# A change to a kernel

A Trainium2 kernel in Tile for eight cores. Each change is traced through the code before it is run; then its result is given, and at the end why.

## The reference

~~~python
import numpy as np
import jax
import jax.numpy as jnp
def _softmax(x, axis=-1):
    return jax.nn.softmax(x, axis=axis)
def _gelu(x):
    return jax.nn.gelu(x, approximate=True)
def _silu(x):
    return jax.nn.silu(x)
def _sigmoid(x):
    return jax.nn.sigmoid(x)
def _layernorm(x, axis=-1, eps=1e-05):
    m = jnp.mean(x, axis=axis, keepdims=True)
    v = jnp.var(x, axis=axis, keepdims=True)
    return (x - m) / jnp.sqrt(v + eps)
def _scatter_add(tgt, idx, src, axis=0):
    return tgt.at[idx].add(src)
def _segment_sum(src, seg, n):
    return jax.ops.segment_sum(src, seg, n)
kernel_name = 'mk_macaron_d1_jaxref_r4_0c7779'
def setup_float32(seed: int=0):
    np.random.seed(seed)
    _w = jnp.asarray
    def _L0_attn_setup():
        import math
        import jax, jax.numpy as jnp
        import numpy as np
        D_MODEL = 256
        N_HEADS = 16
        D_K = D_MODEL // N_HEADS
        D_C = 64
        B, S = (2, 512)
        key = jax.random.key(0)
        ks = jax.random.split(key, 7)
        sd = lambda fan_in: 1.0 / math.sqrt(fan_in)
        return {'x': jax.random.normal(ks[0], (B, S, D_MODEL), dtype=jnp.float32), 'W_dq': jax.random.uniform(ks[1], (D_MODEL, D_C), minval=-sd(D_MODEL), maxval=sd(D_MODEL), dtype=jnp.float32), 'W_uq': jax.random.uniform(ks[2], (D_C, N_HEADS * D_K), minval=-sd(D_C), maxval=sd(D_C), dtype=jnp.float32), 'W_dkv': jax.random.uniform(ks[3], (D_MODEL, D_C), minval=-sd(D_MODEL), maxval=sd(D_MODEL), dtype=jnp.float32), 'W_uk': jax.random.uniform(ks[4], (D_C, N_HEADS * D_K), minval=-sd(D_C), maxval=sd(D_C), dtype=jnp.float32), 'W_uv': jax.random.uniform(ks[5], (D_C, N_HEADS * D_K), minval=-sd(D_C), maxval=sd(D_C), dtype=jnp.float32), 'W_o': jax.random.uniform(ks[6], (N_HEADS * D_K, D_MODEL), minval=-sd(N_HEADS * D_K), maxval=sd(N_HEADS * D_K), dtype=jnp.float32)}
    _L0_attn_in = _L0_attn_setup()
    def _L0_ffn_setup():
        import jax, jax.numpy as jnp
        import numpy as np
        E = 8
        K = 2
        S = 1
        THRESHOLD = 0.7
        NORM_TOPK = True
        H = 256
        F = 256
        B, SEQ = (2, 256)
        key = jax.random.key(0)
        k1, k2, k3, k4, k5 = jax.random.split(key, 5)
        hidden_states = jax.random.normal(k1, (B, SEQ, H), jnp.float32)
        gate_weight = jax.random.normal(k2, (E, H), jnp.float32) * 0.02
        gate_up_proj = jax.random.normal(k3, (E, 2 * F, H), jnp.float32) * 0.02
        down_proj = jax.random.normal(k4, (E, H, F), jnp.float32) * 0.02
        sim = jax.random.uniform(k5, (E, E), jnp.float32)
        sim = (sim + sim.T) / 2.0
        sim = sim.at[jnp.arange(E), jnp.arange(E)].set(1.0)
        return {'hidden_states': hidden_states, 'gate_weight': gate_weight, 'gate_up_proj': gate_up_proj, 'down_proj': down_proj, 'similarity_matrix': sim}
    _L0_ffn_in = _L0_ffn_setup()
    _d = {'L0_attn_x': _L0_attn_in['x'], 'L0_attn_W_dq': _L0_attn_in['W_dq'], 'L0_attn_W_uq': _L0_attn_in['W_uq'], 'L0_attn_W_dkv': _L0_attn_in['W_dkv'], 'L0_attn_W_uk': _L0_attn_in['W_uk'], 'L0_attn_W_uv': _L0_attn_in['W_uv'], 'L0_attn_W_o': _L0_attn_in['W_o'], 'L0_ffn_gate_weight': _L0_ffn_in['gate_weight'], 'L0_ffn_gate_up_proj': _L0_ffn_in['gate_up_proj'], 'L0_ffn_down_proj': _L0_ffn_in['down_proj'], 'L0_ffn_similarity_matrix': _L0_ffn_in['similarity_matrix']}
    _x0 = _d['L0_attn_x']
    _d['L0_attn_x'] = jax.random.normal(jax.random.fold_in(jax.random.key(0), 1), (4, 1024, 256), dtype=_x0.dtype)
    del _x0
    return _d
def reference_float32(L0_attn_x, L0_attn_W_dq, L0_attn_W_uq, L0_attn_W_dkv, L0_attn_W_uk, L0_attn_W_uv, L0_attn_W_o, L0_ffn_gate_weight, L0_ffn_gate_up_proj, L0_ffn_down_proj, L0_ffn_similarity_matrix):
    def _L0_attn_ref(x, W_dq, W_uq, W_dkv, W_uk, W_uv, W_o):
        import math
        import jax, jax.numpy as jnp
        import numpy as np
        D_MODEL = 256
        N_HEADS = 16
        D_K = D_MODEL // N_HEADS
        D_C = 64
        B, S = (2, 512)
        Bx, Sx, _ = x.shape
        c_q = x @ W_dq
        Q = (c_q @ W_uq).reshape(Bx, Sx, N_HEADS, D_K)
        c_kv = x @ W_dkv
        K = (c_kv @ W_uk).reshape(Bx, Sx, N_HEADS, D_K)
        V = (c_kv @ W_uv).reshape(Bx, Sx, N_HEADS, D_K)
        scores = jnp.einsum('bqhd,bkhd->bhqk', Q, K) / math.sqrt(D_K)
        causal = jnp.tril(jnp.ones((Sx, Sx), dtype=bool))
        scores = jnp.where(causal, scores, -jnp.inf)
        attn = jax.nn.softmax(scores, axis=-1)
        out = jnp.einsum('bhqk,bkhd->bqhd', attn, V).reshape(Bx, Sx, N_HEADS * D_K)
        return out @ W_o
    def _L0_ffn_ref(hidden_states, gate_weight, gate_up_proj, down_proj, similarity_matrix):
        import jax, jax.numpy as jnp
        import numpy as np
        E = 8
        K = 2
        S = 1
        THRESHOLD = 0.7
        NORM_TOPK = True
        H = 256
        F = 256
        B, SEQ = (2, 256)
        b, s, h = hidden_states.shape
        x = hidden_states.reshape(-1, h)
        N = x.shape[0]
        logits = x @ gate_weight.T
        probs = jax.nn.softmax(logits.astype(jnp.float32), axis=-1)
        top_w, top_i = jax.lax.top_k(probs, K)
        if NORM_TOPK:
            top_w = top_w / jnp.clip(jnp.sum(top_w, -1, keepdims=True), 1e-12)
        primary_mask = jnp.zeros((E,), bool).at[top_i[:, :S].reshape(-1)].set(True)
        sim = jnp.where(primary_mask[None, :], similarity_matrix.astype(jnp.float32), -jnp.inf)
        best_j = jnp.argmax(sim, axis=-1)
        best_sim = jnp.max(sim, axis=-1)
        ids = jnp.arange(E)
        expert_map = jnp.where(~primary_mask & (best_sim >= THRESHOLD), best_j, ids)
        rerouted = expert_map[top_i]
        rows = jnp.arange(N)[:, None]
        dense = jnp.zeros((N, E), top_w.dtype).at[rows, rerouted].add(top_w)
        fw, fi = jax.lax.top_k(dense, K)
        combine = jnp.zeros((N, E), fw.dtype).at[rows, fi].add(jnp.where(fw > 0, fw, 0.0))
        gu = jnp.einsum('nh,efh->enf', x, gate_up_proj)
        g, u = jnp.split(gu, 2, axis=-1)
        hmid = jax.nn.silu(g) * u
        y = jnp.einsum('enf,ehf->enh', hmid, down_proj)
        out = jnp.einsum('ne,enh->nh', combine, y)
        return out.reshape(b, s, h)
    x = L0_attn_x
    x = x + 0.5 * _L0_ffn_ref(_layernorm(x, axis=-1), L0_ffn_gate_weight, L0_ffn_gate_up_proj, L0_ffn_down_proj, L0_ffn_similarity_matrix)
    x = x + _L0_attn_ref(_layernorm(x, axis=-1), L0_attn_W_dq, L0_attn_W_uq, L0_attn_W_dkv, L0_attn_W_uk, L0_attn_W_uv, L0_attn_W_o)
    x = x + 0.5 * _L0_ffn_ref(_layernorm(x, axis=-1), L0_ffn_gate_weight, L0_ffn_gate_up_proj, L0_ffn_down_proj, L0_ffn_similarity_matrix)
    return x
_drawn_inputs = setup_float32
def setup_float32(seed=0):
    import zlib
    import numpy as np
    out = dict(_drawn_inputs(seed))
    spreads = {}
    factors = {'L0_attn_W_dq': 8.0,
     'L0_attn_W_uq': 8.0,
     'L0_attn_W_dkv': 3.416,
     'L0_attn_W_uk': 8.0,
     'L0_attn_W_uv': 3.472,
     'L0_attn_W_o': 3.519,
     'L0_ffn_gate_weight': 5.39,
     'L0_ffn_gate_up_proj': 4.695,
     'L0_ffn_down_proj': 4.695}
    for name, (base, spread) in spreads.items():
        noise = np.random.default_rng([zlib.crc32(name.encode()), seed]).standard_normal(out[name].shape)
        drawn = base * np.exp(spread * noise) if base else spread * noise
        out[name] = jnp.asarray(drawn.astype(out[name].dtype))
    for name, factor in factors.items():
        out[name] = (out[name] * factor).astype(out[name].dtype)
    return out
def setup_inputs():
    return {k: jnp.asarray(v).astype(jnp.bfloat16) for k, v in setup_float32(0).items()}
def reference(**inputs):
    out = reference_float32(**{k: v.astype(jnp.float32) for k, v in inputs.items()})
    return jax.tree.map(lambda v: v.astype(jnp.bfloat16), out)
~~~

## The kernel

This version passes the check below.

~~~python
from collections import deque
import numpy as np
import concourse.bass as bass
from concourse import mybir
F16 = mybir.dt.float16
BF = mybir.dt.bfloat16
F32 = mybir.dt.float32
U32 = mybir.dt.uint32
ALU = mybir.AluOpType
ACT = mybir.ActivationFunctionType
AX = mybir.AxisListType
GROUPS = [list(range(8))]
BIG = 60000.0
def input_shard_spec():
    return {"L0_attn_x": (("core_a", "core_b"), None, None)}
class K:
    pass
def load_consts(k):
    nc, cp = k.nc, k.cp
    pid = nc.partition_id()
    k.par = pid % 2
    k.bat = pid // 2
    x = k.ins["L0_attn_x"]
    k.x = cp.tile([128, 4, 256], BF, name="x")
    xv = x[0].rearrange("(t a p q) d -> p a q t d", t=4, a=2, p=2, q=64)
    nc.sync.dma_start(out=k.x[0:64], in_=xv[bass.ds(k.par, 1), 0].squeeze(0))
    nc.scalar.dma_start(out=k.x[64:128], in_=xv[bass.ds(k.par, 1), 1].squeeze(0))
    cst = np.zeros((128, 681), np.float16)
    cst[:, 0:128] = np.eye(128)
    cst[:, 256:264] = np.arange(8)
    cst[16::32, 264] = 1.0
    for q in range(64):
        cst[q, 265 + q : 521 : 64] = 1.0
    for p in range(128):
        cst[p, 521 + 32 * (p // 32) + 16] = 1.0
        cst[p, 649 + p % 32] = 1.0
    cc = cp.tile([128, 681], F16, name="cst")
    nc.sync.dma_start(out=cc[:], in_=nc.inline_tensor(cst, name="c_cst")[:, :])
    k.id16 = cc[:, 0:128]
    k.sel = cc[:, 265:521]
    k.bm = cc[:, 521:649]
    k.seln = cc[:, 649:681]
    k.idb = cp.tile([128, 128], BF, name="idb")
    nc.vector.tensor_copy(k.idb[:], k.id16)
    k.mhalf = cp.tile([128, 4], F32, name="mhalf")
    nc.vector.memset(k.mhalf[:], -0.5)
    warm = cp.tile([128, 4], F32, name="warm")
    nc.scalar.activation(warm[:], k.mhalf[:], ACT.Silu)
    k.Vaug = cp.tile([128, 8, 16, 17], F16, name="Vaug")
    nc.vector.memset(k.Vaug[:, :, :, 16:17], 1.0)
    k.P = []
    for Tp in range(2):
        p = cp.tile([128, 2, 8, 4, 128], F16, name=f"P{Tp}")
        nc.vector.memset(p[:, :, 0, :, 0:64], 0.0)
        k.P.append(p)
    k.Qa = []
    for i in range(2):
        q = cp.tile([128, 4, 4, 4, 32], F16, name=f"Qa{i}")
        nc.gpsimd.memset(q[:], 0.0)
        k.Qa.append(q)
    k.Qb = []
    for i in range(2):
        q = cp.tile([128, 2, 4, 128], F16, name=f"Qb{i}")
        nc.vector.memset(q[:], 0.0)
        k.Qb.append(q)
    k.Wuk = cp.tile([64, 16, 32], BF, name="Wukp")
    k.Wuq = cp.tile([128, 16, 32], BF, name="Wuqp")
    nc.vector.memset(k.Wuk[:], 0.0)
    nc.vector.memset(k.Wuq[:], 0.0)
    k.zero = cp.tile([128, 512], F16, name="zero")
    nc.vector.memset(k.zero[:], 0.0)
    g, d = k.ins["L0_ffn_gate_up_proj"], k.ins["L0_ffn_down_proj"]
    gw = cp.tile([8, 256], BF, name="gw")
    nc.scalar.dma_start(out=gw[:], in_=k.ins["L0_ffn_gate_weight"][:, :])
    k.wg, k.wdn = [], []
    for e in range(0, 8, 2):
        wn = k.wp.tile([128, 2, 4, 256], BF, tag="wng", name="wng", bufs=4)
        nc.sync.dma_start(out=wn[:], in_=g[e : e + 2].rearrange("e (t p) h -> p e t h", p=128))
        k.wg += [wn[:, 0], wn[:, 1]]
    for e in range(0, 8, 4):
        wn = k.wp.tile([128, 4, 2, 256], BF, name="wnd", bufs=2)
        nc.sync.dma_start(out=wn[:], in_=d[e : e + 4].rearrange("e (t p) f -> p e t f", p=128))
        k.wdn += [wn[:, i] for i in range(4)]
    k.sim = cp.tile([8, 8], BF, name="sim")
    nc.sync.dma_start(out=k.sim[:], in_=k.ins["L0_ffn_similarity_matrix"][:, :])
    k.gw = gw
    k.wgT = cp.tile([128, 8, 2, 512], BF, name="wgT")
    k.wdT = cp.tile([128, 8, 2, 256], BF, name="wdT")
    k.cc = cc
    k.id32 = cp.tile([8, 8], F32, name="id32")
    nc.vector.tensor_copy(k.id32[:], k.id16[0:8, 0:8])
    k.iota8 = cp.tile([128, 8], F32, name="iota8")
    nc.vector.tensor_copy(k.iota8[:], cc[:, 256:264])
    k.kbias = cp.tile([128, 1], F32, name="kbias")
    nc.vector.tensor_copy(k.kbias[:], cc[:, 264:265])
    k.ones = cp.tile([128, 16], F16, name="ones")
    nc.vector.memset(k.ones[:], 1.0)
def gate_T(k):
    nc, cp = k.nc, k.cp
    mean = cp.tile([8, 1], F32, name="gmean")
    nc.vector.tensor_reduce(mean[:], k.gw[:], axis=AX.X, op=ALU.add)
    nc.vector.tensor_scalar(mean[:], mean[:], 1.0 / 256, None, ALU.mult)
    gc = cp.tile([8, 256], F32, name="gc")
    nc.vector.tensor_scalar(gc[:], k.gw[:], mean[:], None, ALU.subtract)
    gh = cp.tile([8, 2, 256], F16, name="gh")
    nc.vector.tensor_copy(gh[:, 0], gc[:])
    nc.vector.tensor_tensor(gh[:, 1], gc[:], gh[:, 0], ALU.subtract)
    k.gT = cp.tile([128, 2, 2, 8], F16, name="gT")
    gp = k.sm.tile([128, 2, 2, 8], F16, tag="sm", name="gp")
    for i in range(2):
        for hk in range(2):
            nc.tensor.transpose(gp[:, i, hk], gh[:, i, 128 * hk : 128 * hk + 128], k.id16[0:8, 0:8])
    nc.vector.tensor_copy(k.gT[:], gp[:])
def attn_consts(k):
    nc, cp = k.nc, k.cp
    m = np.zeros((2, 128, 1152), np.float16)
    q, kk = np.arange(64)[:, None], np.arange(128)[None, :]
    for p in range(2):
        one = np.where(kk > 64 * p + q, -BIG, 0.0).astype(np.float16)
        for h in range(2):
            m[p, :, 512 * h + 384 : 512 * h + 512] = np.tile(one[32 * h : 32 * h + 32], (4, 1))
        m[p, :, 1024:1152] = np.tile(one, (2, 1))
    mk = cp.tile([128, 1152], F16, name="mask")
    mt = nc.inline_tensor(m, name="c_mask")
    nc.sync.dma_start(out=mk[:], in_=mt[bass.ds(k.par, 1), :, :].squeeze(0))
    k.mrow = [mk[:, 512 * h : 512 * h + 512] for h in range(2)]
    k.maskq = mk[:, 1024:1152]
    k.Wd = cp.tile([128, 2, 128], BF, name="Wdc")
    nc.gpsimd.dma_start(out=k.Wd[:, :, 0:64], in_=k.ins["L0_attn_W_dkv"].rearrange("(t p) c -> p t c", p=128))
    nc.gpsimd.dma_start(out=k.Wd[:, :, 64:128], in_=k.ins["L0_attn_W_dq"].rearrange("(t p) c -> p t c", p=128))
    wuk = cp.tile([64, 256], BF, name="wuk")
    wuq = cp.tile([128, 256], BF, name="wuq")
    k.wuv = cp.tile([64, 256], BF, name="wuv")
    nc.sync.dma_start(out=wuk[:], in_=k.ins["L0_attn_W_uk"][:, :])
    nc.sync.dma_start(out=wuq[64:128, :], in_=k.ins["L0_attn_W_uq"][:, :])
    nc.sync.dma_start(out=k.wuv[:], in_=k.ins["L0_attn_W_uv"][:, :])
    k.wo = cp.tile([128, 2, 256], BF, name="wo")
    nc.sync.dma_start(out=k.wo[:], in_=k.ins["L0_attn_W_o"].rearrange("(t p) c -> p t c", p=128))
    nc.gpsimd.tensor_copy(k.Wuk[:, :, 0:16], wuk.rearrange("p (h d) -> p h d", d=16))
    nc.gpsimd.tensor_scalar(
        k.Wuq[64:128, :, 0:16], wuq[64:128, :].rearrange("p (h d) -> p h d", d=16), 0.25, 1.0, ALU.mult, ALU.mult
    )
def transpose_expert(k, e):
    nc = k.nc
    pg = k.mm.tile([128, 2, 512], BF, tag="mm", name="pg")
    for hk in range(2):
        for t in range(4):
            nc.tensor.transpose(pg[:, hk, 128 * t : 128 * t + 128], k.wg[e][:, t, 128 * hk : 128 * hk + 128], k.idb[:])
    if e % 3 == 2:
        nc.vector.tensor_copy(k.wgT[:, e], pg[:])
    else:
        nc.scalar.copy(k.wgT[:, e], pg[:])
def transpose_down(k, e):
    nc = k.nc
    pd = k.mm.tile([128, 2, 2, 256], BF, tag="mm", name="pd")
    for i in range(2):
        for fk in range(2):
            for t in range(2):
                nc.tensor.transpose(
                    pd[:, i, fk, 128 * t : 128 * t + 128], k.wdn[e + i][:, t, 128 * fk : 128 * fk + 128], k.idb[:]
                )
    nc.vector.tensor_copy(k.wdT[:, e : e + 2], pd[:])
class LN:
    def __init__(self, k, src, ts):
        nc, wp = k.nc, k.wp
        self.k = k
        mv = wp.tile([128, 2, 2], F32, name="mv", bufs=2)
        for i, t in enumerate(ts):
            st = wp.tile([128, 6], F32, name="st", bufs=2)
            nc.vector.bn_stats(st[:], src[:, t])
            nc.vector.bn_aggr(mv[:, i], st[:])
        rs = self.rs = wp.tile([128, 2], F32, name="rs", bufs=2)
        ve = wp.tile([128, 2], F32, name="ve", bufs=2)
        nc.vector.tensor_scalar(ve[:], mv[:, :, 1], 1e-5, None, ALU.add)
        nc.gpsimd.tensor_tensor(rs[:], ve[:], k.mhalf[:, 0:2], ALU.pow)
        self.xh = wp.tile([128, 2, 256], F16, name="xh", bufs=2)
        for i, t in enumerate(ts):
            nc.vector.tensor_scalar(
                self.xh[:, i], src[:, t], mv[:, i, 0:1], rs[:, i : i + 1], ALU.subtract, ALU.mult
            )
    def high(self):
        self.hi = transposed(self.k, self.xh, F16, "hT")
        return self
def transposed(k, xh, dt, name, bufs=2):
    nc = k.nc
    pt = k.sm.tile([128, 2, 256], dt, tag="sm", name="lnpt")
    xT = k.wp.tile([128, 2, 256], dt, name=name, bufs=bufs)
    for hk in range(2):
        for t in range(2):
            nc.tensor.transpose(
                pt[:, hk, 128 * t : 128 * t + 128],
                xh[:, t, 128 * hk : 128 * hk + 128],
                k.id16 if dt == F16 else k.idb[:],
            )
    nc.vector.tensor_copy(xT[:], pt[:])
    return xT
class Route:
    def __init__(self, k, src, ts, c, W, oh):
        self.k, self.src, self.ts, self.c, self.W, self.oh = k, src, ts, c, W, oh
    def split(self):
        k, nc, wp = self.k, self.k.nc, self.k.wp
        if self.src.dtype == BF:
            return
        t0, t1 = self.ts
        assert t1 > t0
        pair = self.src[:, t0 : t1 + 1 : t1 - t0]
        self.hl = wp.tile([128, 2, 2, 256], F16, name="hl", bufs=1)
        nc.gpsimd.tensor_copy(self.hl[:, 0], pair)
        nc.gpsimd.tensor_tensor(self.hl[:, 1], pair, self.hl[:, 0], ALU.subtract)
    def turn(self):
        k = self.k
        if self.src.dtype == BF:
            t0, t1 = self.ts
            self.xT = [transposed(k, self.src[:, t0 : t1 + 1 : t1 - t0], BF, "rT")]
        else:
            self.xT = [transposed(k, self.hl[:, i], F16, "rT") for i in range(2)]
    def choose(self):
        k, nc, wp, c, oh = self.k, self.k.nc, self.k.wp, self.c, self.oh
        lg = k.sm.tile([128, 2, 8], F32, tag="sm", name="lg")
        terms = [(x, i) for x in self.xT for i in range(2)]
        for t in range(2):
            n = 0
            for xT, i in terms:
                for hk in range(2):
                    nc.tensor.matmul(
                        lg[:, t],
                        lhsT=xT[:, hk, 128 * t : 128 * t + 128],
                        rhs=k.gT[:, i, hk],
                        start=n == 0,
                        stop=n == 2 * len(terms) - 1,
                    )
                    n += 1
        ls = wp.tile([128, 2, 8], F32, name="ls", bufs=2)
        nc.vector.tensor_copy(ls[:], lg[:])
        mx = self.mx = wp.tile([128, 2, 8], F32, name="mx8", bufs=2)
        ix = wp.tile([128, 2, 8], U32, name="ix8", bufs=2)
        for t in range(2):
            nc.vector.max(mx[:, t], ls[:, t])
        for t in range(2):
            nc.vector.max_index(ix[:, t], mx[:, t], ls[:, t])
        ixf = self.ixf = wp.tile([128, 2, 2], F32, name="ixf", bufs=2)
        nc.vector.tensor_copy(ixf[:], ix[:, :, 0:2])
        self.io = k.iota8.unsqueeze(1).to_broadcast([128, 2, 8])
        nc.vector.tensor_tensor(
            oh[:, 2 * c : 2 * c + 2], self.io, ixf[:, :, 0:1].to_broadcast([128, 2, 8]), ALU.is_equal
        )
    def weigh(self, rs, WT):
        k, nc, wp, c = self.k, self.k.nc, self.k.wp, self.c
        df = wp.tile([128, 2], F32, name="df", bufs=2)
        nc.gpsimd.tensor_tensor(df[:], self.mx[:, :, 1], self.mx[:, :, 0], ALU.subtract)
        nc.gpsimd.tensor_tensor(df[:], df[:], rs[:], ALU.mult)
        th = wp.tile([128, 2], F32, name="rth", bufs=2)
        nc.scalar.activation(th[:], df[:], ACT.Tanh, scale=0.5)
        oh2 = wp.tile([128, 2, 8], F32, name="oh2", bufs=2)
        nc.vector.tensor_tensor(oh2[:], self.io, self.ixf[:, :, 1:2].to_broadcast([128, 2, 8]), ALU.is_equal)
        w12 = wp.tile([128, 2, 2], F32, name="w12", bufs=2)
        nc.gpsimd.tensor_scalar(w12[:, :, 0], th[:], -1.0, 1.0, ALU.mult, ALU.add)
        nc.gpsimd.tensor_scalar(w12[:, :, 1], th[:], 1.0, None, ALU.add)
        dn = wp.tile([128, 2], F32, name="dn", bufs=2)
        nc.gpsimd.tensor_tensor(dn[:], w12[:, :, 0], w12[:, :, 1], ALU.add)
        nc.gpsimd.tensor_scalar(dn[:], dn[:], 1e-12, None, ALU.max)
        nc.vector.reciprocal(dn[:], dn[:])
        nc.gpsimd.tensor_tensor(w12[:], w12[:], dn.unsqueeze(2).to_broadcast([128, 2, 2]), ALU.mult)
        nc.gpsimd.tensor_tensor(oh2[:], oh2[:], w12[:, :, 1:2].to_broadcast([128, 2, 8]), ALU.mult)
        wa = wp.tile([128, 2, 8], F32, name="wa", bufs=2)
        nc.gpsimd.tensor_tensor(
            wa[:], self.oh[:, 2 * c : 2 * c + 2], w12[:, :, 0:1].to_broadcast([128, 2, 8]), ALU.mult
        )
        nc.gpsimd.tensor_tensor(self.W[:, 2 * c : 2 * c + 2], wa[:], oh2[:], ALU.add)
        pw = k.sm.tile([8, 2, 128], F16, tag="sm", name="pw")
        for t in range(2):
            nc.tensor.transpose(pw[:, t], self.W[:, 2 * c + t], k.id16)
        nc.vector.tensor_copy(WT[:, 256 * c : 256 * c + 256], pw.rearrange("p t q -> p (t q)"))
def primary_exchange(k, oh, name):
    nc, wp = k.nc, k.wp
    pc = k.sm.tile([16, 4, 8], F32, tag="sm", name="pc")
    nc.tensor.matmul(pc[:], lhsT=k.ones[:], rhs=oh[:], start=True, stop=True)
    cnt = wp.tile([16, 8], F32, name=name + "cnt")
    nc.vector.tensor_reduce(cnt[:], pc.rearrange("p t e -> p e t"), axis=AX.X, op=ALU.add)
    allc = wp.tile([16, 8, 8], F32, name=name + "allc")
    with k.tc.collective(replica_groups=GROUPS, shared_outs=[allc[:]], sems=1) as cc:
        inc = cc.remote_dma_broadcast_einops(allc[:], cnt[:], remote_sem=cc.sems[0], repeat="R p f -> S p R f")
        cc.wait_inc(cc.sems[0], inc, acquire=[allc[:]])
    tot = wp.tile([8, 8], F32, name=name + "tot")
    nc.vector.tensor_reduce(tot[:], allc[0:8].rearrange("p r e -> p e r"), axis=AX.X, op=ALU.add)
    prim = wp.tile([8, 8], F32, name=name + "prim")
    nc.gpsimd.tensor_scalar(prim[:], tot[:], 0.5, None, ALU.is_gt)
    pen = wp.tile([8, 8], F32, name=name + "pen")
    nc.gpsimd.tensor_scalar(pen[:], prim[:], -1.0, 1e30, ALU.add, ALU.mult)
    sm = wp.tile([8, 8], F32, name=name + "sm")
    nc.gpsimd.tensor_tensor(sm[:], k.sim[:], prim[:], ALU.mult)
    nc.gpsimd.tensor_tensor(sm[:], sm[:], pen[:], ALU.add)
    bm = wp.tile([8, 8], F32, name=name + "bm")
    bi = wp.tile([8, 8], U32, name=name + "bi")
    nc.vector.max(bm[:], sm[:])
    nc.vector.max_index(bi[:], bm[:], sm[:])
    bj = wp.tile([8, 1], F32, name=name + "bj")
    nc.gpsimd.tensor_copy(bj[:], bi[:, 0:1])
    pself = wp.tile([8, 8], F32, name=name + "pself")
    nc.gpsimd.tensor_tensor(pself[:], prim[:], k.id32[:], ALU.mult)
    own = wp.tile([8, 1], F32, name=name + "own")
    nc.vector.tensor_reduce(own[:], pself[:], axis=AX.X, op=ALU.add)
    cond = wp.tile([8, 1], F32, name=name + "cond")
    nc.gpsimd.tensor_scalar(cond[:], bm[:, 0:1], 0.7, None, ALU.is_ge)
    nown = wp.tile([8, 1], F32, name=name + "nown")
    nc.gpsimd.tensor_scalar(nown[:], own[:], -1.0, -1.0, ALU.add, ALU.mult)
    nc.gpsimd.tensor_tensor(cond[:], cond[:], nown[:], ALU.mult)
    mj = wp.tile([8, 8], F32, name=name + "mj")
    nc.vector.scalar_tensor_tensor(mj[:], k.iota8[0:8, :], bj[:, 0:1], k.id32[:], ALU.is_equal, ALU.subtract)
    nc.vector.scalar_tensor_tensor(mj[:], mj[:], cond[:, 0:1], k.id32[:], ALU.mult, ALU.add)
    mb = wp.tile([8, 8], F16, name=name + "mb")
    nc.vector.tensor_scalar(mb[:], mj[:], 0.25, None, ALU.mult)
    return mb
def moe_gu(k, xT, hu, e, silu):
    nc, wp = k.nc, k.wp
    p = [k.mm.tile([128, 512], F32, tag="mm", name=n) for n in ("g", "u")]
    for s, off in ((0, 0), (1, 256)):
        for fh in range(2):
            for hk in range(2):
                nc.tensor.matmul(
                    p[s][:, 256 * fh : 256 * fh + 256],
                    lhsT=k.wgT[:, e, hk, off + 128 * fh : off + 128 * fh + 128],
                    rhs=xT[:, hk, :],
                    start=hk == 0,
                    stop=hk == 1,
                )
    ho = hu[:, e].rearrange("p a b -> p (a b)")
    if silu:
        sg = wp.tile([128, 512], F32, name="th", bufs=3)
        nc.scalar.activation(sg[:], p[0][:], ACT.Silu)
        nc.vector.scalar_tensor_tensor(ho, sg[:], 2.0, p[1][:], ALU.mult, ALU.mult)
        return
    th = wp.tile([128, 512], F32, name="th", bufs=3)
    nc.scalar.activation(th[:], p[0][:], ACT.Tanh, scale=0.5)
    hg = wp.tile([128, 512], F32, name="hg", bufs=2)
    nc.vector.scalar_tensor_tensor(hg[:], th[:], 1.0, p[0][:], ALU.add, ALU.mult)
    nc.vector.tensor_tensor(ho, hg[:], p[1][:], ALU.mult)
def moe_wb(k, mb, WT, c):
    nc, wp = k.nc, k.wp
    wb = wp.tile([128, 8, 256], F16, name="wb", bufs=2)
    for q in range(4):
        pb = k.mm.tile([128, 2, 256], F32, tag="mm", name="pb")
        for i in range(2):
            nc.tensor.matmul(
                pb[:, i], lhsT=mb[:, 2 * q + i : 2 * q + i + 1].to_broadcast([8, 128]), rhs=WT[:, 256 * c : 256 * c + 256], start=True, stop=True
            )
        nc.scalar.copy(wb[:, 2 * q : 2 * q + 2], pb[:])
    return wb
def moe_hw(k, hu, wb, on_pool):
    nc, wp = k.nc, k.wp
    hw = [None] * 8
    for e in sorted(range(8), key=lambda e: e not in on_pool):
        hw[e] = wp.tile([128, 2, 256], F16, name=f"hw{e}", bufs=1)
        eng = nc.gpsimd if e in on_pool else nc.vector
        eng.tensor_tensor(hw[e][:], hu[:, e], wb[:, e].unsqueeze(1).to_broadcast([128, 2, 256]), ALU.mult)
    return hw
def moe_down(k, hw, i, out, res):
    nc = k.nc
    acc = k.sm.tile([128, 256], F32, tag="sm", name="acc")
    for e in range(8):
        for fk in range(2):
            nc.tensor.matmul(
                acc[:],
                lhsT=hw[e][:, fk, 128 * i : 128 * i + 128],
                rhs=k.wdT[:, e, fk, :],
                start=e == 0 and fk == 0,
                stop=e == 7 and fk == 1,
            )
    nc.vector.tensor_tensor(out, acc[:], res, ALU.add)
def project_c(k, ln, c, cT):
    nc = k.nc
    pc = k.sm.tile([128, 256], F32, tag="sm", name="pcT")
    for hk in range(2):
        nc.tensor.matmul(pc[:], lhsT=k.Wd[:, hk], rhs=ln.hi[:, hk, :], start=hk == 0, stop=hk == 1)
    nc.vector.tensor_copy(cT[:, c], pc[:])
def exchange_c(k, cT, c, crecv):
    with k.tc.collective(replica_groups=GROUPS, shared_outs=[crecv[:]], sems=1) as cc:
        inc = cc.remote_dma_broadcast_einops(
            crecv[:], cT[0:64, c], remote_sem=cc.sems[0], repeat="R p f -> S p R f"
        )
        cc.wait_inc(cc.sems[0], inc, acquire=[crecv[:]])
def build_kv(k, crecv, c):
    nc, wp = k.nc, k.wp
    kvx = wp.tile([64, 4, 2, 64], F16, name="kvx", bufs=2)
    rv = crecv.rearrange("p (b r) f -> p b r f", r=2)[:, bass.ds(k.bat, 1)].squeeze(1)
    nc.gpsimd.tensor_copy(
        kvx.rearrange("p j r t -> p r j t"), rv.rearrange("p r (j t) -> p r j t", t=64)
    )
    kf = kvx.rearrange("p j r t -> p (j r t)")
    for T in range(4):
        pk = k.mm.tile([128, 512], F32, tag="mm", name="pk")
        nc.tensor.matmul(
            pk[:], lhsT=k.Wuk[:, 4 * T : 4 * T + 4].rearrange("p h d -> p (h d)"), rhs=kf[:], start=True, stop=True
        )
        nc.scalar.activation(k.KT[:, T, 512 * c : 512 * c + 512], pk[:], ACT.Identity, bias=k.kbias[:])
    for q in range(2):
        pv = k.mm.tile([128, 2, 256], F32, tag="mm", name="pv")
        for i in range(2):
            o = 256 * q + 128 * i
            nc.tensor.matmul(pv[:, i], lhsT=kf[:, o : o + 128], rhs=k.wuv[:], start=True, stop=True)
        i = 4 * c + 2 * q
        nc.vector.tensor_copy(k.Vaug[:, i : i + 2, :, 0:16], pv.rearrange("p i (h d) -> p i h d", d=16))
def project_q(k, cT, J, Ts, stop):
    nc = k.nc
    c, o, n = J // 2, 128 * (J % 2), len(Ts)
    pq = k.pqp.tile([128, n, 128], F32, tag="pq", name="pq")
    for x, T in enumerate(Ts):
        nc.tensor.matmul(
            pq[:, x],
            lhsT=k.Wuq[64:128, 4 * T : 4 * T + 4].rearrange("p h d -> p (h d)"),
            rhs=cT[64:128, c, o : o + 128],
            start=x == 0,
            stop=stop and x == n - 1,
            skip_group_check=True,
        )
    return pq
def queries(k, cT, J, i):
    nc = k.nc
    pq = project_q(k, cT, J, range(4), True)
    Q = k.wp.tile([128, 4, 128], F16, name="Q1", bufs=1)
    nc.scalar.copy(Q[:], pq[:])
    for g in range(4):
        r = slice(32 * g, 32 * g + 32)
        nc.gpsimd.tensor_copy(k.Qa[i][r, :, :, g], Q[r].rearrange("p t (a n) -> p t a n", n=32))
    return k.Qa[i]
def queries_max(k, cT, J, Tp, mx):
    nc = k.nc
    R = k.wp.tile([128, 8, 32], F16, name="R", bufs=1)
    nc.vector.tensor_tensor(
        R[:],
        k.seln.unsqueeze(1).to_broadcast([128, 8, 32]),
        mx.rearrange("p x a -> p (x a)").unsqueeze(2).to_broadcast([128, 8, 32]),
        ALU.mult,
    )
    pq = project_q(k, cT, J, (2 * Tp, 2 * Tp + 1), False)
    nc.tensor.matmul(
        pq.rearrange("p x q -> p (x q)"),
        lhsT=k.bm,
        rhs=R.rearrange("p b n -> p (b n)"),
        start=False,
        stop=True,
        skip_group_check=True,
    )
    Q = k.Qb[Tp]
    for g in range(4):
        r = slice(32 * g, 32 * g + 32)
        if g % 2:
            nc.vector.tensor_copy(Q[r, :, g], pq[r])
        else:
            nc.scalar.copy(Q[r, :, g], pq[r])
    return Q
def row_max(k, Q, J, Tp, mx):
    nc, wp = k.nc, k.wp
    for x in range(2):
        T = 2 * Tp + x
        for a in range(4):
            n = (2 * J + a // 2 + 1) * 128
            mt = wp.tile([128, 1], F32, name="mt", bufs=4)
            for s in range(0, n, 512):
                w = min(512, n - s)
                whole = s + w == n
                ps = k.mm.tile([128, 512], F32, tag="mm", name="p1")
                nc.tensor.matmul(
                    ps[:, 0:w],
                    lhsT=Q[:, T, a].rearrange("p g n -> p (g n)"),
                    rhs=k.KT[:, T, s : s + w],
                    start=True,
                    stop=True,
                )
                junk = wp.tile([128, 512], F16, name="junk", bufs=2)
                nc.vector.tensor_tensor_reduce(
                    out=junk[:, 0:w],
                    in0=ps[:, 0:w],
                    in1=k.mrow[a % 2][:, 512 - w : 512] if whole else k.zero[:, 0:w],
                    scale=-1.0,
                    scalar=mt[:] if s else 3.0e38,
                    op0=ALU.add,
                    op1=ALU.min,
                    accum_out=mx[:, x, a : a + 1] if whole else mt[:],
                )
                yield
def scores_exp(k, Q2, J, Tp):
    nc = k.nc
    for x in range(2):
        for b in range(2 * J + 2):
            i = 2 * J + 1 - b
            lo = 64 if b == 0 else 0
            ps = k.mm.tile([128, 4, 128], F32, tag="mm", name="p2")
            nc.tensor.matmul(
                ps[:, :, lo:128],
                lhsT=k.KT[:, 2 * Tp + x, 128 * i : 128 * i + 128],
                rhs=Q2[:, x, :, lo:128],
                start=True,
                stop=b > 1,
                skip_group_check=True,
            )
            if b < 2:
                nc.tensor.matmul(
                    ps[:, :, lo : lo + 64],
                    lhsT=k.maskq,
                    rhs=k.sel.rearrange("p (g n) -> p g n", g=4),
                    start=False,
                    stop=True,
                    skip_group_check=True,
                )
            nc.scalar.activation(k.P[Tp][:, x, b, :, lo:128], ps[:, :, lo:128], ACT.Exp)
            yield
def attn_out(k, J):
    nc, wp = k.nc, k.wp
    av = k.sm.tile([128, 16, 17], F32, tag="sm", name="av")
    for T in range(4):
        for g in range(4):
            h = 4 * T + g
            for b in range(2 * J + 2):
                i = 2 * J + 1 - b
                nc.tensor.matmul(
                    av[:, h],
                    lhsT=k.P[T // 2][:, T % 2, b, g],
                    rhs=k.Vaug[:, i, h],
                    start=(h == 0 and b == 0),
                    stop=b == 2 * J + 1,
                    skip_group_check=True,
                )
        if T % 2:
            yield
    rc = wp.tile([128, 16, 1], F32, name="rc", bufs=2)
    nc.vector.reciprocal(rc[:], av[:, :, 16:17])
    at = wp.tile([128, 16, 16], F16, name="at", bufs=2)
    nc.vector.tensor_tensor(at[:], av[:, :, 0:16], rc.to_broadcast([128, 16, 16]), ALU.mult)
    af = at.rearrange("p h d -> p (h d)")
    yield
    pt = k.sm.tile([128, 2, 128], F16, tag="sm", name="atp")
    for kt in range(2):
        nc.tensor.transpose(pt[:, kt], af[:, 128 * kt : 128 * kt + 128], k.id16)
    aT = wp.tile([128, 2, 128], F16, name="aT", bufs=2)
    nc.vector.tensor_copy(aT[:], pt[:])
    yield
    po = k.sm.tile([128, 256], F32, tag="sm", name="po")
    for kt in range(2):
        nc.tensor.matmul(po[:], lhsT=aT[:, kt], rhs=k.wo[:, kt], start=kt == 0, stop=kt == 1)
    nc.vector.tensor_tensor(k.x2[:, J], po[:], k.x1[:, J], ALU.add)
    yield
def attention(k, cT, extra):
    stages = [(J, Tp) for J in (0, 1, 3, 2) for Tp in range(2)]
    aux = deque()
    Q1 = {}
    def step():
        while aux:
            try:
                next(aux[0])
                return
            except StopIteration:
                aux.popleft()
    mx = {}
    def maxima(J, Tp):
        mx[(J, Tp)] = k.wp.tile([128, 2, 4], F16, name="mx", bufs=2)
        yield from row_max(k, Q1[J], J, Tp, mx[(J, Tp)])
    def exps(J, Tp):
        Q2 = queries_max(k, cT, J, Tp, mx[(J, Tp)])
        yield from scores_exp(k, Q2, J, Tp)
    order = [st[0] for st in stages if st[1] == 0]
    Q1[order[0]] = queries(k, cT, order[0], 0)
    for t in range(len(stages) + 2):
        units = []
        if t < len(stages):
            J, Tp = stages[t]
            n = 16 if J >= 2 else 8
            g = maxima(J, Tp)
            units += [((i + 0.5) / n, g) for i in range(n)]
        if 0 < t <= len(stages):
            J, Tp = stages[t - 1]
            n = 4 * J + 4
            g = exps(J, Tp)
            units += [(0.3 + 0.7 * (i + 0.5) / n, g) for i in range(n)]
        if t > 1 and stages[t - 2][1] == 1:
            aux.append(attn_out(k, stages[t - 2][0]))
        aux.extend(extra.get(t, ()))
        units.sort(key=lambda u: u[0])
        for i, (_, g) in enumerate(units):
            next(g)
            step()
            if i == len(units) // 4 and t + 1 < len(stages) and stages[t + 1][0] not in Q1:
                J = stages[t + 1][0]
                Q1[J] = queries(k, cT, J, order.index(J) % 2)
    while aux:
        step()
def store(k, ot, t):
    nc, tc = k.nc, k.tc
    ev = k.wp.tile([128, 8, 256], BF, tag="wng", name="ev", bufs=4)
    with tc.collective(replica_groups=GROUPS, shared_outs=[ev[:]], sems=1) as cc:
        inc = cc.remote_dma_broadcast_einops(ev[:], ot[:], remote_sem=cc.sems[0], repeat="R p f -> S p R f")
        cc.wait_inc(cc.sems[0], inc, acquire=[ev[:]])
    for a in range(2):
        eng = nc.sync if a == 0 else nc.scalar
        for b in range(4):
            eng.dma_start(
                out=k.outs[0][b].rearrange("(t a p q) d -> t a q p d", t=4, a=2, p=2, q=64)[t, a],
                in_=ev[64 * a : 64 * a + 64, 2 * b : 2 * b + 2],
            )
def kernel(tc, ins, outs):
    nc = tc.nc
    k = K()
    k.tc, k.nc, k.ins, k.outs = tc, nc, ins, outs
    PS = bass.MemoryType.PSUM
    with (
        tc.tile_pool(name="cp", bufs=1) as cp,
        tc.tile_pool(name="wp", bufs=1) as wp,
        tc.tile_pool(name="mmp", bufs=5, space=PS) as mm,
        tc.tile_pool(name="pqp", bufs=1, space=PS) as pqp,
        tc.tile_pool(name="smp", bufs=2, space=PS) as sm,
    ):
        k.cp, k.wp, k.mm, k.sm, k.pqp = cp, wp, mm, sm, pqp
        load_consts(k)
        k.x1 = cp.tile([128, 4, 256], F32, name="x1")
        k.x2 = cp.tile([128, 4, 256], F32, name="x2")
        k.KT = cp.tile([128, 4, 1024], F16, name="KT")
        cT = cp.tile([128, 2, 256], F16, name="cT")
        hu = [cp.tile([128, 8, 2, 256], F16, name=f"hu{c}") for c in range(2)]
        def router(n):
            oh = wp.tile([128, 4, 8], F16, name="onehot" + n)
            W = wp.tile([128, 4, 8], F16, name="W" + n)
            WT = wp.tile([8, 512], F16, name="WT" + n)
            return oh, W, WT
        oh, W, WT = router("1")
        gate_T(k)
        rt = [Route(k, k.x, (2 * c, 2 * c + 1), c, W, oh) for c in range(2)]
        for r in rt:
            r.turn()
        ln = [LN(k, k.x, (0, 1)).high()]
        for r in rt:
            r.choose()
        mb = primary_exchange(k, oh, "m")
        ln.append(LN(k, k.x, (2, 3)).high())
        for c in range(2):
            rt[c].weigh(ln[c].rs, WT)
        for e in range(8):
            transpose_expert(k, e)
        for e in range(8):
            moe_gu(k, ln[0].hi, hu[0], e, True)
        attn_consts(k)
        for e in range(0, 8, 2):
            transpose_down(k, e)
        def mid(c):
            wb = moe_wb(k, mb, WT, c)
            hw = moe_hw(k, hu[c], wb, (6, 7))
            for i in range(2):
                moe_down(k, hw, i, k.x1[:, 2 * c + i], k.x[:, 2 * c + i])
            la = LN(k, k.x1, (2 * c, 2 * c + 1)).high()
            project_c(k, la, c, cT)
            crecv = cp.tile([64, 8, 256], F16, name=f"crecv{c}")
            exchange_c(k, cT, c, crecv)
            return crecv
        def mid_steps(c):
            wb = moe_wb(k, mb, WT, c)
            yield
            hw = moe_hw(k, hu[c], wb, (6, 7))
            yield
            yield
            for i in range(2):
                moe_down(k, hw, i, k.x1[:, 2 * c + i], k.x[:, 2 * c + i])
                yield
            la = LN(k, k.x1, (2 * c, 2 * c + 1))
            yield
            yield
            la.high()
            yield
            project_c(k, la, c, cT)
            crecv = cp.tile([64, 8, 256], F16, name=f"crecv{c}")
            exchange_c(k, cT, c, crecv)
            cr.append(crecv)
            yield
        cr = []
        for _ in mid_steps(0):
            pass
        for e in range(5):
            moe_gu(k, ln[1].hi, hu[1], e, True)
        build_kv(k, cr[0], 0)
        def gu_b():
            for e in range(5, 8):
                moe_gu(k, ln[1].hi, hu[1], e, False)
                yield
        oh2, W2, WT2 = router("2")
        halves = [(0, 1), (2, 3)]
        ln2 = [None, None]
        def head2(c):
            r = Route(k, k.x2, halves[c], c, W2, oh2)
            l = ln2[c] = LN(k, k.x2, halves[c])
            r.split()
            yield
            yield
            l.high()
            yield
            yield
            r.turn()
            yield
            yield
            r.choose()
            yield
            yield
            yield
            yield
            r.weigh(l.rs, WT2)
            yield
        def kv_b():
            build_kv(k, cr[1], 1)
            yield
        def gu_a(lo, hi, silu):
            for e in range(lo, hi):
                moe_gu(k, ln2[0].hi, hu[0], e, silu)
                yield
                yield
        if True:
            attention(k, cT, {0: [gu_b(), mid_steps(1)], 4: [kv_b()], 5: [head2(0), gu_a(0, 8, False)]})
        for _ in head2(1):
            pass
        mb = primary_exchange(k, oh2, "m")
        for e in range(8):
            moe_gu(k, ln2[1].hi, hu[1], e, True)
        for c in range(2):
            wb = moe_wb(k, mb, WT2, c)
            hw = moe_hw(k, hu[c], wb, (7,))
            for i, t in enumerate(halves[c]):
                ot = wp.tile([128, 256], BF, name="ot", bufs=2)
                moe_down(k, hw, i, ot[:], k.x2[:, t])
                store(k, ot, t)
~~~

## The check

Each version is built for the chip and then run in the instruction-level simulator with its race detector on. The run must end, and the outputs must be finite and agree with the reference within bounds. A version can fail by a data race, a semaphore race, a deadlock, NaN or inf, wrong values, a read of memory that it has not written, or a refusal by the build. The simulator fills memory that was never written with NaN and refuses most reads of bytes that still belong to an earlier tile. Tile gives a tile its slot at its first write; tiles of one tag take their slots in the order in which the code first writes them, while other ready work may be reordered; a deadlock over slots is found when the kernel is built. The race detector takes semaphore waits and drains, with what follows from them, as order. Queue order serves between TensorE's matmuls and transposes, except in the row-tile case below; on another engine it does not order a compute instruction's write after an earlier compute instruction's read, whatever the distance. It also counts as data races, when nothing orders them, two engines on one PSUM bank and 32-partition quadrant, reads included; two matmuls from different row tiles of one tiling mode into one bank and quadrant; and two Pool instructions in which different Q7 cores both read or both write the same 16 partitions, the cores being counted from each operand's start partition. A wait on an engine's compute instruction covers its earlier compute instructions. Most reads of SBUF or PSUM bytes last written under another tensor's name are refused, padding included.

## Change 1, to the kernel above

~~~diff
--- before.py
+++ after.py
@@ -505,41 +505,35 @@
                 )
             nc.scalar.activation(k.P[Tp][:, x, b, :, lo:128], ps[:, :, lo:128], ACT.Exp)
             yield
-def attn_out(k, J):
+def attn_out(k, J, Tp, aT):
     nc, wp = k.nc, k.wp
-    av = k.sm.tile([128, 16, 17], F32, tag="sm", name="av")
-    for T in range(4):
+    av = k.sm.tile([128, 8, 17], F32, tag="sm", name="av")
+    for x in range(2):
         for g in range(4):
-            h = 4 * T + g
             for b in range(2 * J + 2):
-                i = 2 * J + 1 - b
                 nc.tensor.matmul(
-                    av[:, h],
-                    lhsT=k.P[T // 2][:, T % 2, b, g],
-                    rhs=k.Vaug[:, i, h],
-                    start=(h == 0 and b == 0),
+                    av[:, 4 * x + g],
+                    lhsT=k.P[Tp][:, x, b, g],
+                    rhs=k.Vaug[:, 2 * J + 1 - b, 8 * Tp + 4 * x + g],
+                    start=(x == 0 and g == 0 and b == 0),
                     stop=b == 2 * J + 1,
                     skip_group_check=True,
                 )
-        if T % 2:
-            yield
-    rc = wp.tile([128, 16, 1], F32, name="rc", bufs=2)
+    rc = wp.tile([128, 8, 1], F32, name="rc", bufs=2)
     nc.vector.reciprocal(rc[:], av[:, :, 16:17])
-    at = wp.tile([128, 16, 16], F16, name="at", bufs=2)
-    nc.vector.tensor_tensor(at[:], av[:, :, 0:16], rc.to_broadcast([128, 16, 16]), ALU.mult)
-    af = at.rearrange("p h d -> p (h d)")
+    at = wp.tile([128, 8, 16], F16, name="at", bufs=2)
+    nc.vector.tensor_tensor(at[:], av[:, :, 0:16], rc.to_broadcast([128, 8, 16]), ALU.mult)
     yield
-    pt = k.sm.tile([128, 2, 128], F16, tag="sm", name="atp")
-    for kt in range(2):
-        nc.tensor.transpose(pt[:, kt], af[:, 128 * kt : 128 * kt + 128], k.id16)
-    aT = wp.tile([128, 2, 128], F16, name="aT", bufs=2)
-    nc.vector.tensor_copy(aT[:], pt[:])
+    pt = k.sm.tile([128, 128], F16, tag="sm", name="atp")
+    nc.tensor.transpose(pt[:], at.rearrange("p h d -> p (h d)"), k.id16)
+    nc.vector.tensor_copy(aT[:, Tp], pt[:])
     yield
-    po = k.sm.tile([128, 256], F32, tag="sm", name="po")
-    for kt in range(2):
-        nc.tensor.matmul(po[:], lhsT=aT[:, kt], rhs=k.wo[:, kt], start=kt == 0, stop=kt == 1)
-    nc.vector.tensor_tensor(k.x2[:, J], po[:], k.x1[:, J], ALU.add)
-    yield
+    if Tp == 1:
+        po = k.sm.tile([128, 256], F32, tag="sm", name="po")
+        for kt in range(2):
+            nc.tensor.matmul(po[:], lhsT=aT[:, kt], rhs=k.wo[:, kt], start=kt == 0, stop=kt == 1)
+        nc.vector.tensor_tensor(k.x2[:, J], po[:], k.x1[:, J], ALU.add)
+        yield
 def attention(k, cT, extra):
     stages = [(J, Tp) for J in (0, 1, 3, 2) for Tp in range(2)]
     aux = deque()
@@ -551,7 +545,7 @@
                 return
             except StopIteration:
                 aux.popleft()
-    mx = {}
+    mx, aT = {}, {}
     def maxima(J, Tp):
         mx[(J, Tp)] = k.wp.tile([128, 2, 4], F16, name="mx", bufs=2)
         yield from row_max(k, Q1[J], J, Tp, mx[(J, Tp)])
@@ -571,9 +565,14 @@
             J, Tp = stages[t - 1]
             n = 4 * J + 4
             g = exps(J, Tp)
-            units += [(0.3 + 0.7 * (i + 0.5) / n, g) for i in range(n)]
-        if t > 1 and stages[t - 2][1] == 1:
-            aux.append(attn_out(k, stages[t - 2][0]))
+            units += [((i + 0.3) / n if i else -1.0, g) for i in range(n)]
+        if t > 1:
+            J, Tp = stages[t - 2]
+            if Tp == 0:
+                aT[J] = k.wp.tile([128, 2, 128], F16, name="aT", bufs=2)
+            g = attn_out(k, J, Tp, aT[J])
+            next(g)
+            aux.appendleft(g)
         aux.extend(extra.get(t, ()))
         units.sort(key=lambda u: u[0])
         for i, (_, g) in enumerate(units):
~~~

### Trace

1. The hunks, in order.
   - `attn_out(k, J, Tp, aT)`: `av` shrinks from [128,16,17] to [128,8,17] F32 (tag "sm", 2 bufs). The loops run over x, g and b for one half Tp, reading `k.P[Tp]` and `k.Vaug`. The yield inside the T loop goes.
   - `rc` and `at` shrink to 8 heads. `pt` becomes [128,128] F16 (tag "sm") and is copied into `aT[:, Tp]`. `po` and the write of `k.x2[:, J]` happen only when `Tp == 1`.
   - `attention`: a dict `aT` is added beside `mx`.
   - The exps units get keys `(i + 0.3) / n if i else -1.0`. At each t > 1 an `attn_out` for stage t-2 is made, advanced once with `next(g)`, and put at the front of `aux`. `aT[J]` (wp, 2 bufs) is made when Tp is 0.

2. Head indexing. The old code paired `k.P[T // 2][:, T % 2, b, g]` with Vaug head 4T+g. With T = 2Tp+x that is head 8Tp+4x+g, exactly the new `8 * Tp + 4 * x + g`. For Tp=1, x=1, g=3 it gives 15, the last head. The block index `2 * J + 1 - b` is unchanged.

3. PSUM accumulation in `av`. 8·17 = 136 fp32, or 544 bytes, within one 2 KiB bank. `start` is set only for x=0, g=0, b=0, and M is 128. The Trainium skill's PSUM page states that a first_mm matmul clears the bits of the whole bank over the quadrants written, and that a matmul without it overwrites where the bit is clear. Heads 1 to 7 therefore overwrite at b=0 and add afterwards. They use disjoint columns, so no group loses its sum.

4. Shapes after `av`. `rc` is [128,8,1] broadcast to [128,8,16]. `at` flattens to [128,128] F16, and its transpose goes to an F16 `pt` with unit step and even runs. Row 16·(local head)+d of `aT[:, Tp]` is old column 128·Tp+16·h+d, so `rhs=k.wo[:, kt]` still meets kt = Tp. One PSUM input per VectorE operation remains, or `av` with the SBUF `rc`.

5. Are P blocks complete and not yet overwritten when `next(g)` reads them? Stages are 0:(0,0), 1:(0,1), 2:(1,0), 3:(1,1), 4:(3,0), 5:(3,1), 6:(2,0), 7:(2,1). Exps of stage s run in t=s+1 with 4J+4 units, equal to the 2·(2J+2) yields. The attn_out of stage s is issued at the top of t=s+2. In that t the exps of stage s+1 write the other `k.P`. The same P is next written at t=s+3. For s=0: written at t=1, read at t=2, rewritten by stage 2 at t=3. Columns 0:64 of b=0 were set by `nc.vector.memset(p[:, :, 0, :, 0:64], 0.0)` and exps never write them. Tile records these reads and writes and orders them.

6. Is `mx` finished when the exps' first unit moves to key -1.0? `queries_max` reads `mx[(J, Tp)]` of stage t-1. Maxima of that stage ran in t-1: for J=0 or 1 each row has one chunk (n is 128 to 512), giving 8 yields; for J=2 or 3 there are two chunks (640 to 1024), giving 16. These match `n = 16 if J >= 2 else 8`, so all eight `accum_out` columns are written. With 2 bufs, mx(t) reuses the slot of mx(t-2), whose reader was issued in t-1.

7. Does placing attn_out ahead of `kv_b` at t=4 let row_max read KT columns 512 and up before they are written? First, what is in `aux` by then: `gu_b` has 3 yields and `mid_steps(1)` has 9, 12 in all. t=0 gives 8 steps and t=1 gives 8+4, so both are finished in t=1. The attn_out of t=2 and of t=3 drain within their 12 and 16 steps. At t=4 the deque is [attn_out(1,0), kv_b].

8. Units at t=4: maxima of (3,0) have keys 0.031, 0.094, and so on; exps of (1,1), n=8, have -1.0, 0.1625, and so on. Unit 0 is exps, and its `step()` runs attn_out's transpose. Unit 1 is maxima chunk s=0, w=512, reading KT 0:512; its `step()` gets StopIteration, pops, loops, and runs `kv_b`'s whole `build_kv`. Unit 2 (0.094) is chunk s=512, w=384, reading KT 512:896. `kv_b` was emitted one unit earlier, so the read follows the write in program order and Tile makes it a dependency. The margin is one unit. The exps of t=4 are for J=1 and read KT only up to column 511.

9. Does `head2(0)` see `x2` for J=0 and 1? x2[:,0] comes at t=3. At t=5 attn_out(1,1) is at the front; `aux.extend` puts head2 after it. Step 1 does `pt`, step 2 does `po` and x2[:,1], and step 3 pops it and starts head2, whose `LN` reads x2. `k.x1` for J=2 and 3 was written by mid_steps(1) in t=1.

10. From t=6 on, attn_out interrupts head2 or gu_a between yields. Could a tag slot be held across that? `lnpt`, `lg`, `pw`, `g` and `u` are each written and consumed between two yields. `av`, `pt` and `po` likewise. No "sm" tile survives a yield, so two slots serve in order with no cycle. `rT`, `hl` and `hT` are not allocated by attn_out.

11. `aT` slots. aT[0] is first written at t=2 and last read at t=3; aT[1] spans t=4 to 5; aT[3] reuses the first slot at t=6. Half 0 is copied at t before half 1 at t+1, so `po` reads no unwritten half. `at` and `rc`, 2 bufs, are consumed within the same t.

12. The tail. At t=8 there are 12 exps units, enough for attn_out(2,0). At t=9 `units` is empty; `next(g)` does the AV of (2,1), and `while aux: step()` runs `pt` and `po` first, then any remaining aux work. x2[:,2] is thus written before head2(1), which follows attention.

13. Name rebinding. `J, Tp = stages[t - 2]` happens after the maxima and exps generators were created with bound arguments, and the later `J = stages[t + 1][0]` is assigned afresh. Qa alternation is untouched: Q1[3] goes to Qa[0] in t=3, whose last reader was stage 1.

14. Weighing: indices, bank state, slots and program order all close. The riskiest new access is the t=4 read of KT from column 512 by row_max, now with attn_out ahead of `kv_b`. It is closed by the key `-1.0` in `units`, together with the pop-and-continue in `step()`, which runs `kv_b` after the second unit. A pass is expected.

Verdict before the run: it passes the check (chance of passing: 93 in 100).

### Result

The version passed the check.

## Why change 1 passed

A near version produced NaN or inf:

~~~text
concourse.bass_interp.WorkerFailure: Worker process crashed during simulation: 1 (exit code 1), 2 (exit code 1), 4 (exit code 1), 5 (exit code 1), 6 (exit code 1), 7 (exit code 1), 8 (exit code 1)
Worker 1 raised bass_rust.NonfiniteError: rc_1204 has 592 nonfinite elements, 1.806640625%
(The other workers' errors are in this exception's `raised`, and on stderr.)
~~~

From that version to this one (the hunks that bear on the fault; one other is left out):

~~~diff
--- before.py
+++ after.py
@@ -506,39 +506,33 @@
             nc.scalar.activation(k.P[Tp][:, x, b, :, lo:128], ps[:, :, lo:128], ACT.Exp)
             yield
-def attn_out(k, J):
+def attn_out(k, J, Tp, aT):
     nc, wp = k.nc, k.wp
-    av = k.sm.tile([128, 16, 17], F32, tag="sm", name="av")
-    for T in range(4):
+    av = k.sm.tile([128, 8, 17], F32, tag="sm", name="av")
+    for x in range(2):
         for g in range(4):
-            h = 4 * T + g
             for b in range(2 * J + 2):
-                i = 2 * J + 1 - b
                 nc.tensor.matmul(
-                    av[:, h],
-                    lhsT=k.P[T // 2][:, T % 2, b, g],
-                    rhs=k.Vaug[:, i, h],
-                    start=(h == 0 and b == 0),
+                    av[:, 4 * x + g],
+                    lhsT=k.P[Tp][:, x, b, g],
+                    rhs=k.Vaug[:, 2 * J + 1 - b, 8 * Tp + 4 * x + g],
+                    start=(x == 0 and g == 0 and b == 0),
                     stop=b == 2 * J + 1,
                     skip_group_check=True,
                 )
-        if T % 2:
-            yield
-    rc = wp.tile([128, 16, 1], F32, name="rc", bufs=2)
+    rc = wp.tile([128, 8, 1], F32, name="rc", bufs=2)
     nc.vector.reciprocal(rc[:], av[:, :, 16:17])
-    at = wp.tile([128, 16, 16], F16, name="at", bufs=2)
-    nc.vector.tensor_tensor(at[:], av[:, :, 0:16], rc.to_broadcast([128, 16, 16]), ALU.mult)
-    af = at.rearrange("p h d -> p (h d)")
+    at = wp.tile([128, 8, 16], F16, name="at", bufs=2)
+    nc.vector.tensor_tensor(at[:], av[:, :, 0:16], rc.to_broadcast([128, 8, 16]), ALU.mult)
     yield
-    pt = k.sm.tile([128, 2, 128], F16, tag="sm", name="atp")
-    for kt in range(2):
-        nc.tensor.transpose(pt[:, kt], af[:, 128 * kt : 128 * kt + 128], k.id16)
-    aT = wp.tile([128, 2, 128], F16, name="aT", bufs=2)
-    nc.vector.tensor_copy(aT[:], pt[:])
+    pt = k.sm.tile([128, 128], F16, tag="sm", name="atp")
+    nc.tensor.transpose(pt[:], at.rearrange("p h d -> p (h d)"), k.id16)
+    nc.vector.tensor_copy(aT[:, Tp], pt[:])
     yield
-    po = k.sm.tile([128, 256], F32, tag="sm", name="po")
-    for kt in range(2):
-        nc.tensor.matmul(po[:], lhsT=aT[:, kt], rhs=k.wo[:, kt], start=kt == 0, stop=kt == 1)
-    nc.vector.tensor_tensor(k.x2[:, J], po[:], k.x1[:, J], ALU.add)
-    yield
+    if Tp == 1:
+        po = k.sm.tile([128, 256], F32, tag="sm", name="po")
+        for kt in range(2):
+            nc.tensor.matmul(po[:], lhsT=aT[:, kt], rhs=k.wo[:, kt], start=kt == 0, stop=kt == 1)
+        nc.vector.tensor_tensor(k.x2[:, J], po[:], k.x1[:, J], ALU.add)
+        yield
 def attention(k, cT, extra):
     stages = [(J, Tp) for J in (0, 1, 3, 2) for Tp in range(2)]
@@ -573,6 +567,11 @@
             g = exps(J, Tp)
             units += [((i + 0.3) / n if i else -1.0, g) for i in range(n)]
-        if t > 1 and stages[t - 2][1] == 1:
-            aux.append(attn_out(k, stages[t - 2][0]))
+        if t > 1:
+            J, Tp = stages[t - 2]
+            if Tp == 0:
+                aT[J] = k.wp.tile([128, 2, 128], F16, name="aT", bufs=2)
+            g = attn_out(k, J, Tp, aT[J])
+            next(g)
+            aux.appendleft(g)
         aux.extend(extra.get(t, ()))
         units.sort(key=lambda u: u[0])
~~~

Reading each half in the trip after its exps keeps it right. `next(g)` emits the AV matmuls of stage t-2 before any unit of trip t. At trip t the exps of stage t-1 write the other `k.P`, so the half being read is intact.

The near version already had the key `-1.0`, but kept `aux.append(attn_out(k, stages[t - 2][0]))`, with both halves read from that trip. At t=3 the first unit is the exps of (1,0). It writes `k.P[0][:, 0, 0, :, 64:128]`, and only the following `step()` emits the matmuls of T=0 and 1 for J=0, of which those of T=0 with b=0 read that block. Tile orders accesses as the code emits them, so they read the next query tile's weights.

A row whose weight lay wholly in the lost block, and whose new entries there are zero in F16, sums to zero, and `reciprocal` then gives inf. 592 of 32768 fits 37 values of `rc`, each broadcast 16 times. The message does not say which J.

The older keys, from 0.3 upward, put maxima first, so the read of T=0 and 1 preceded the write. Program order in the code decides it.

On a chip. No chip run of this version is shown, and a pass in the simulator leaves that open.

The trace in hindsight. The forecast was right. Step 5 decided it: stage 0 is written at t=1, read at t=2, and its half rewritten at t=3.

Two steps hold a false statement. Step 9 has `k.x1` for J=2 and 3 written in t=1. `gu_b` takes steps 1 to 3 of t=0, and `mid_steps(1)` makes its two `moe_down` calls in steps 7 and 8 of t=0, so it is one trip earlier and the finding stands. Step 10 is false in its premise: "From t=6 on, attn_out interrupts head2 or gu_a". At t=5 there are 32 units, against 2 steps of attn_out, 11 of `head2` and 16 of `gu_a`, 29 in all, so both are finished before t=6. Its finding about "sm" tiles stands.

Step 14 named the KT read as riskiest; that ordering holds as counted, but the near run points to `k.P`. No step rested on left-out lines. The pass settles, in the simulator, the doubts over `x2`, `aT` and the slots.

To carry over. When units of interleaved generators get new sort keys, check for each reused buffer that the last read of the old contents is emitted before the first unit that overwrites them, since Tile keeps whichever order the code emits.
